# A change to a kernel

A Trainium2 kernel in Tile. Each change is traced through the code before it is run; then its result is given, and at the end why.

## The inputs

From the reference program:

~~~python
kernel_name = 'mk_sandwich_d2_jaxref_r4_1eff1b'
~~~

The reference program's inputs, by name, type and shape:

~~~text
L0_attn_x: float32 [8, 1024, 256]
L0_attn_Wq1: float32 [256, 256]
L0_attn_Wq2: float32 [256, 256]
L0_attn_Wk1: float32 [256, 256]
L0_attn_Wk2: float32 [256, 256]
L0_attn_Wv: float32 [256, 512]
L0_attn_Wo: float32 [512, 256]
L0_attn_lq1: float32 [16, 16]
L0_attn_lk1: float32 [16, 16]
L0_attn_lq2: float32 [16, 16]
L0_attn_lk2: float32 [16, 16]
L0_ffn_W1: float32 [1024, 256]
L0_ffn_b1: float32 [1024]
L0_ffn_W2: float32 [256, 1024]
L0_ffn_b2: float32 [256]
L1_attn_W1: float32 [256, 512]
L1_attn_b1: float32 [512]
L1_attn_W2: float32 [256, 256]
L1_attn_b2: float32 [256]
L1_attn_conv_shared_weight: float32 [16, 15]
L1_ffn_gate_w: float32 [16, 256]
L1_ffn_gate_b: float32 [16]
L1_ffn_We1: float32 [16, 256, 128]
L1_ffn_be1: float32 [16, 128]
L1_ffn_We2: float32 [16, 128, 256]
L1_ffn_be2: float32 [16, 256]
L1_ffn_We3: float32 [16, 256, 128]
L1_ffn_be3: float32 [16, 128]
L1_ffn_ws1: float32 [256, 256]
L1_ffn_bs1: float32 [256]
L1_ffn_ws2: float32 [256, 256]
L1_ffn_bs2: float32 [256]
L1_ffn_ws3: float32 [256, 256]
L1_ffn_bs3: float32 [256]
~~~

## The kernel

This version passes the check below. Parts that the changes do not touch are left out, as marked.

~~~python
import math
from contextlib import ExitStack
import concourse.bass as bass
import concourse.tile as tile
from concourse import mybir
from concourse.bass import ds
from concourse.masks import make_causal_mask, make_identity
from concourse._compat import with_exitstack
F32 = mybir.dt.float32
BF16 = mybir.dt.bfloat16
F32R = mybir.dt.float32r
I32 = mybir.dt.int32
# ... lines 13 to 15 left out
AX = mybir.AxisListType
PSUM = bass.MemoryType.PSUM
P = 128
# ... lines 19 to 31 left out
):
    nc = tc.nc
    B, T, D = x.shape
    NB = T // P
    ND = D // P
    H, HD = lq1.shape
# ... lines 38 to 42 left out
    TAPS = cw.shape[1]
    PAD = TAPS // 2
    E = gate_w.shape[0]
    NG = 4
    TG = 512
    GB = TG // P
    NGRP = T // TG
    const = ctx.enter_context(tc.tile_pool(name="const", bufs=1))
    small = ctx.enter_context(tc.tile_pool(name="small", bufs=3))
    dram = ctx.enter_context(tc.tile_pool(name="dram", bufs=1, space=bass.MemoryType.DRAM))
    x1 = dram.tile([B, T, D], F32, name="x1")
    f1d = dram.tile([P, ND, FF], F32, name="f1d")
    f2d = dram.tile([P, NF, D], F32, name="f2d")
    wall = dram.tile([E, P, 3 * D + 2], F32, name="wall")
    zd = dram.tile([B * T, D], F32, name="zd")
    xnd = [dram.tile([2 * T, D], F32, name=f"xnd{g}") for g in range(B // 2)]
    yd = [dram.tile([4 * T + (E - 1) * P, D], F32, name=f"yd{k}") for k in range(2)]
# ... lines 60 to 62 left out
    nc.vector.tensor_copy(ident16, ident)
    causal = const.tile([P, P], F32, name="causal")
    make_causal_mask(nc, causal, mask_val=NEG)
    causal16 = const.tile([P, P], BF16, name="causal16")
    nc.vector.tensor_copy(causal16, causal)
    ones = const.tile([P, P], F32, name="ones")
# ... lines 69 to 74 stand in the diff
        rstd = small.tile([P, n], F32, tag=f"rstd{tag}", name="rstd")
        nc.gpsimd.tensor_tensor(rstd, ve, nhalf[:, :n], ALU.pow)
        return rstd
    def ln_transposed(xb, n0, dst, c0, work, psum, xn_tag="xn", psum_tag="pt", xn_bufs=None):
        st = small.tile([P, GB, 6], F32, tag="lnst", name="lnst")
        mv = small.tile([P, GB, 2], F32, tag="lnmv", name="lnmv")
        for n in range(GB):
            nc.vector.bn_stats(st[:, n, :], xb[:, n0 + n, :])
        for n in range(GB):
            nc.vector.bn_aggr(mv[:, n, :], st[:, n, :])
        rstd = inv_std(mv[:, :, 1], GB, "ln")
        xn = work.tile([P, GB, D], F32, tag=xn_tag, name="xn", bufs=xn_bufs)
        for n in range(GB):
            nc.vector.tensor_scalar(
                xn[:, n, :], xb[:, n0 + n, :], mv[:, n, 0:1], rstd[:, n : n + 1],
                ALU.subtract, ALU.mult,
            )
        for dc in range(ND):
            pt = psum.tile([P, TG], F32, tag=psum_tag, name="pt")
            for n in range(GB):
                nc.tensor.transpose(
                    pt[:, n * P : (n + 1) * P], xn[:, n, dc * P : (dc + 1) * P], ident
                )
            if dc % 2 == 0:
                nc.scalar.copy(dst[:, dc, c0 : c0 + TG], pt)
            else:
                nc.vector.tensor_copy(dst[:, dc, c0 : c0 + TG], pt)
    def ln_halves(xb, n0, hi, lo, work, psum):
        st = small.tile([P, GB, 6], F32, tag="lnst", name="lnst")
        mv = small.tile([P, GB, 2], F32, tag="lnmv", name="lnmv")
# ... lines 105 to 108 left out
        rstd = inv_std(mv[:, :, 1], GB, "ln")
        xn = work.tile([P, GB, D], F32, tag="xn", name="xn")
# ... lines 111 to 115 left out
        for dc in range(ND):
            pt = psum.tile([P, TG], F32, tag="pt", name="pt")
# ... lines 118 to 123 left out
    def add_normed(y, xs, work, store=None):
        st = small.tile([P, 6], F32, tag="arst", name="arst")
        nc.vector.bn_stats(st, y)
        mv = small.tile([P, 2], F32, tag="armv", name="armv")
        nc.vector.bn_aggr(mv, st)
        rstd = inv_std(mv[:, 1:2], 1, "ar")
        yn = work.tile([P, D], F32, tag="yn", name="yn")
        nc.vector.tensor_scalar(yn, y, mv[:, 0:1], rstd, ALU.subtract, ALU.mult)
        nc.gpsimd.tensor_tensor(xs, xs, yn, ALU.add)
        if store is not None:
            nc.sync.dma_start(store, xs)
    nrow = NF + C1.shape[1] // P + 2 * E + 2 * (ws1.shape[1] // P)
    biasT = const.tile([P, nrow], F32, name="biasT")
    col = {}
    with ExitStack() as L:
        wp = L.enter_context(tc.tile_pool(name="attn_w", bufs=1))
        p1 = L.enter_context(tc.tile_pool(name="attn_1", bufs=1))
        p2 = L.enter_context(tc.tile_pool(name="attn_2", bufs=2))
# ... lines 142 to 145 left out
        NQ = H // 2
# ... lines 147 to 151 left out
        scale = 1.0 / math.sqrt(HD)
# ... lines 153 to 167 left out
        for dc in range(ND):
# ... lines 169 to 197 left out
        def bias_columns():
# ... lines 199 to 211 left out
            pt = pm_tile("pt")
            nc.tensor.transpose(pt[:, :nrow], rows, ident[:nrow, :nrow])
            nc.vector.tensor_copy(biasT, pt[:, :nrow])
        now, waiting, count = [0], [], [0]
        def lazily(fn, columns, first, due):
            count[0] += 1
            waiting.append((now[0] + due, count[0], now[0] + first, columns, fn))
        def catch_up(room):
            for item in sorted(waiting):
                due, _, first, columns, fn = item
                if first <= now[0] and (due <= now[0] or columns <= room):
                    waiting.remove(item)
# ... lines 224 to 226 left out
        def ln_group(b, g):
# ... lines 228 to 231 left out
            st = small.tile([P, GB, 6], F32, tag="lnst", name="lnst")
            mv = small.tile([P, GB, 2], F32, tag="lnmv", name="lnmv")
            rstd = []
# ... lines 235 to 251 left out
            xnT = p2.tile([P, ND, TG], F32, tag="xnT", bufs=4, name="xnT")
            xnTs[b, g] = xnT
            for dc in range(ND):
                pt = pm_tile("pt")
# ... lines 256 to 261 left out
        def values(b, n):
            V = p2.tile([P, H, VD], F32, tag="V", bufs=16, name="V")
            pv = pm_tile("pv")
            for dc in range(ND):
                nc.tensor.matmul(
                    pv, xnTs[b, n // GB][:, dc, (n % GB) * P : (n % GB + 1) * P],
                    WV[:, dc, :, :].rearrange("p h v -> p (h v)"),
                    start=(dc == 0), stop=(dc == ND - 1),
                )
            nc.scalar.copy(V.rearrange("p h v -> p (h v)"), pv)
            nc.gpsimd.memset(V[:, :, VC:VD], 1.0)
            Vs[b, n] = V
            yield
        compact = {}
        def queries_keys(b, a):
# ... lines 277 to 279 left out
            for g in range(NGRP):
                w = TG // 2 if g == 0 else TG
                for W, C in ((WK, KC), (WQ, QC)):
                    raw = p2.tile([P, TG], F32, tag="raw", bufs=1, name="raw")
# ... lines 284 to 314 left out
        def max_rows(b, c):
# ... lines 316 to 321 left out
            pt = pm_tile("pt")
# ... lines 323 to 327 left out
            M = p2.tile([P, T], F32R, tag="M", name="M")
            for m in range(4):
                for s in range(2):
                    r0 = (2 * m + s) * NB
# ... lines 332 to 363 left out
                pt = pm_tile("pt")
# ... lines 365 to 386 left out
            mv = small.tile([P, 2], F32, tag="armv", name="armv")
            rstd = []
            def stats():
                st = small.tile([P, 6], F32, tag="arst", name="arst")
# ... lines 391 to 394 left out
            def add():
                nc.vector.tensor_scalar(y, y, mv[:, 0:1], rstd[0], ALU.subtract, ALU.mult)
                nc.gpsimd.tensor_tensor(xr, xr, y, ALU.add)
                nc.sync.dma_start(x1[b, i * P : (i + 1) * P, :], xr)
            lazily(stats, 600, 1, 3)
            yield
        def ternary(W, dst, tag):
# ... lines 402 to 404 left out
            hs = small.tile([P, 1], F32, tag=f"ths{tag}", bufs=1, name="tern_hs")
# ... lines 406 to 431 left out
            def signs(n):
                w = load(n)
                lo = p2.tile([P, 2 * P], F32, tag="tlo", bufs=1, name="tern_lo")
                wt = p2.tile([P, 2 * P], F32, tag="tt", bufs=1, name="tern_t")
# ... lines 436 to 440 left out
            wt = signs(0)
            yield
            for n, (r, c) in enumerate(src):
                pt = pm_tile("pt")
# ... lines 445 to 451 left out
                if n + 1 < len(src):
                    wt = signs(n + 1)
# ... lines 454 to 473 left out
        NS_ = len(blocks)
# ... lines 475 to 481 left out
        def max_scores(u):
            b, c = order[u // NS_]
            i, k0, w = units[u % NS_]
            Q, KH, KL = quads[b, c][:3]
# ... lines 486 to 512 left out
        def exponentials(t):
            b, c = order[t // NS_]
            g, kb = blocks[t % NS_]
            Q, KH, KL, M = quads[b, c]
# ... lines 517 to 546 left out
        def products(t, es):
# ... lines 548 to 550 left out
            last = GB * (g + 1) - 1
            if kb == 0:
                accs[t // NS_, g] = ps_v.tile([P, TG], F32, tag="acc", name="acc")
            acc = accs[t // NS_, g]
# ... lines 555 to 564 left out
        def combine(n, g):
# ... lines 566 to 569 left out
            pt = pm_tile("pt")
# ... lines 571 to 603 left out
        for b in range(B):
            n0 = b * NQ
# ... lines 606 to 632 left out
        for k, (W, dst) in enumerate(((F1, f1d), (F2, f2d))):
            spread(later(ternary, W, dst, k), free[18 * k : 18 * k + 18])
        total = NQT * NS_
        with tc.manual_schedule():
# ... lines 637 to 639 left out
            while t <= max(plan) or waiting:
# ... lines 641 to 654 left out
    xpool = ctx.enter_context(tc.tile_pool(name="x", bufs=1))
    X = []
    for b in range(B):
        xb = xpool.tile([P, NB, D], F32, tag=f"x{b}", name=f"x{b}")
        X.append(xb)
    def load_x(b):
        half = NB // 2
        for h in range(2):
            nc.scalar.dma_start(
                X[b][:, h * half : (h + 1) * half, :],
                x1[b, h * half * P : (h + 1) * half * P, :].rearrange("(n p) d -> p n d", p=P),
            )
    load_x(0)
    lw = ctx.enter_context(tc.tile_pool(name="late_w", bufs=1))
    FB2 = lw.tile([P, D], F32, name="FB2")
    nc.sync.dma_start(FB2, fb2.partition_broadcast(P))
    C1s = lw.tile([P, ND, 2 * D], F32, name="C1s")
# ... lines 672 to 684 stand in the diff
    S2 = lw.tile([P, NS, D], F32, name="S2")
    EB2 = lw.tile([E + 1, D], F32, name="EB2")
    GBs = lw.tile([P, E], F32, name="GBs")
    gw = lw.tile([E, D], F32, name="gw")
    gwT = lw.tile([P, ND, E], F32, name="gwT")
    def load_experts():
# ... lines 691 to 695 left out
        nc.gpsimd.dma_start(GBs, gate_b.partition_broadcast(P))
        nc.gpsimd.dma_start(gw, gate_w)
    with ExitStack() as L:
        p1 = L.enter_context(tc.tile_pool(name="ffn_1", bufs=1))
        p2 = L.enter_context(tc.tile_pool(name="ffn_2", bufs=2))
        p3 = L.enter_context(tc.tile_pool(name="ffn_3", bufs=3))
        ps_t = L.enter_context(tc.tile_pool(name="fps_t", bufs=2, space=PSUM))
        ps_h = L.enter_context(tc.tile_pool(name="fps_h", bufs=2, space=PSUM))
        ps_y = L.enter_context(tc.tile_pool(name="fps_y", bufs=2, space=PSUM))
        F1T = p1.tile([P, ND, FF], F32R, name="F1T")
# ... lines 706 to 710 left out
        for b in range(B):
            if b == 1:
                load_experts()
            for g in range(NGRP):
# ... lines 715 to 717 left out
                py = [ps_y.tile([P, 2, D], F32, tag=f"py{j}", name="py") for j in range(2)]
                for f in range(NF):
                    ph = ps_h.tile([P, TG], F32, tag="ph", name="ph")
                    for dc in range(ND):
                        for half in (xh, xl):
                            nc.tensor.matmul(
                                ph, F1T[:, dc, f * P : (f + 1) * P], half[:, dc, :],
                                start=(dc == 0 and half is xh),
                                stop=(dc == ND - 1 and half is xl),
                            )
                    fb = biasT[:, col["f1"] + f : col["f1"] + f + 1]
                    gl = p2.tile([P, TG], F32, tag="gl", name="gl")
                    nc.scalar.activation(gl, ph, AF.Gelu, bias=fb, scale=1.0)
                    hh = p3.tile([P, TG], F32R, tag="hh", name="hh")
                    nc.scalar.activation(hh, ph, AF.Gelu, bias=fb, scale=1.0)
                    hl = p3.tile([P, TG], F32R, tag="hl", name="hl")
                    nc.vector.tensor_tensor(hl, gl, hh.bitcast(F32), ALU.subtract)
                    for n in range(GB):
                        for half in (hh, hl):
                            nc.tensor.matmul(
                                py[n // 2][:, n % 2, :],
                                half[:, n * P : (n + 1) * P], F2T[:, f, :],
                                start=(f == 0 and n % 2 == 0 and half is hh),
                                stop=(f == NF - 1 and half is hl),
                                skip_group_check=True,
                            )
                for n in range(GB):
                    y = p2.tile([P, D], F32, tag="y", name="y")
# ... lines 746 to 817 stand in the diff
        LT = 2 * NT // P + E - 1
        EG = E // NG
        pt = ps_t.tile([P, TG], F32, tag="pt", name="pt")
        for dc in range(ND):
            nc.tensor.transpose(
                pt[:, dc * E : (dc + 1) * E], gw[:, dc * P : (dc + 1) * P], ident[:E, :E]
            )
        nc.vector.tensor_copy(gwT.rearrange("p c e -> p (c e)"), pt[:, : ND * E])
        tri = p1.tile([P, NG, NG], F32, name="tri")
# ... lines 827 to 829 left out
        rev = p1.tile([P, E], F32, name="rev")
        for e in range(E):
            nc.vector.memset(rev[:, e : e + 1], float(E - e))
        ahead = p1.tile([P, P], F32, name="ahead")
        nc.gpsimd.affine_select(
            out=ahead, in_=ones, compare_op=ALU.is_gt, fill=0.0, base=0,
            pattern=[[1, P]], channel_multiplier=-1,
        )
        def ramp(n, step, base, each, name):
            i = p1.tile([P, n], I32, name=f"{name}_i")
            nc.gpsimd.iota(i, pattern=[[step, n]], base=base, channel_multiplier=each)
            f = p1.tile([P, n], F32, name=name)
            nc.vector.tensor_copy(f, i)
            return f
        cols = ramp(P, 1, 0, 0, "cols")
        rows128 = ramp(NGB, P, 0, 0, "rows128")
# ... lines 846 to 894 stand in the diff
                    nc.tensor.matmul(
                        pl[:, n * E : (n + 1) * E],
                        xnT[:, dc, n * P : (n + 1) * P], gwT[:, dc, :],
                        start=(dc == 0), stop=(dc == ND - 1),
                    )
            lg = pl[:, : GB * E].rearrange("p (n e) -> p n e", e=E)
            def t(shape, tag):
                return p2.tile(shape, F32, tag=f"g_{tag}", name=f"g_{tag}")
            nm = t([P, GB], "nm")
            nc.vector.tensor_reduce(nm, lg, AX.X, ALU.max, negate=True)
            orig = t([P, GB, E], "orig")
            nc.vector.tensor_tensor(orig, lg, bc(nm, E), ALU.add)
            nc.scalar.activation(orig, orig, AF.Exp)
            yield
            hs = [None] * NS
            hs[0] = shared(xnT, 0)
            sm = t([P, GB], "sm")
            nc.vector.tensor_reduce(sm, orig, AX.X, ALU.add)
            rs = t([P, GB], "rs")
            nc.vector.reciprocal(rs, sm)
# ... lines 915 to 921 left out
            hi, lo = t([P, GB, E // 2], "hi"), t([P, GB, E // 2], "lo")
# ... lines 923 to 933 left out
            sg = gs.unsqueeze(3).to_broadcast([P, GB, NG, NG])
# ... lines 935 to 949 left out
            for r in range(2):
# ... lines 951 to 957 left out
                nc.vector.tensor_reduce(mx, pr, AX.X, ALU.max)
                nc.vector.tensor_tensor(pr, pr, bc(mx, E), ALU.is_equal)
                if r == 0:
                    nc.vector.scalar_tensor_tensor(sc, pr, NEG, sc, ALU.mult, ALU.add)
                yield
            p0, p1_ = (G["pick"][r][:, s * GB : (s + 1) * GB, :] for r in range(2))
            both = G["M"][:, s * GB : (s + 1) * GB, :]
            nc.vector.tensor_tensor(both, p0, p1_, ALU.add)
            cb = t([P, GB, E + 1], "cb")
            nc.vector.memset(cb[:, :, E : E + 1], 1.0)
            nc.vector.tensor_tensor(cb[:, :, :E], both, orig, ALU.mult)
            wp = t([P, GB, E], "wp")
            for r, pr in enumerate((p0, p1_)):
                nc.vector.tensor_tensor(wp, pr, orig, ALU.mult)
                nc.vector.tensor_reduce(
                    G["w"][r][:, s * GB : (s + 1) * GB], wp, AX.X, ALU.add
                )
            yield
            yield
# ... lines 977 to 983 stand in the diff
                tok = slice(n * P, (n + 1) * P)
                py = ps_y.tile([P, 512], F32, tag="py", name="py")
                for j in range(NS):
                    nc.tensor.matmul(
# ... lines 988 to 994 stand in the diff
                if n % 2 == 1:
                    yield
        def shared(xnT, j):
            ps = []
            for W in (S1, S3):
                ph = ps_h.tile([P, TG], F32, tag="ph", name="ph")
                for dc in range(ND):
                    nc.tensor.matmul(
                        ph, W[:, dc, j * P : (j + 1) * P], xnT[:, dc, :],
                        start=(dc == 0), stop=(dc == ND - 1),
# ... lines 1005 to 1013 stand in the diff
            return hT
        def route(g, G):
            M = G["M"]
            def t(shape, tag, dt=F32):
                pool = p1 if dt == F32 else p2
                return pool.tile(shape, dt, tag=f"r_{tag}", name=f"r_{tag}")
            pr = ps_h.tile([P, 2, NGB * E], F32, tag="ph", name="pr")
            mf = M.rearrange("p n e -> p (n e)")
            nc.tensor.matmul(pr[:, 0, :], ones, mf, start=True, stop=True)
            nc.tensor.matmul(pr[:, 1, :], ahead, mf, start=True, stop=True)
            tot, run = t([P, NGB, E], "tot"), t([P, NGB, E], "run")
            nc.scalar.copy(tot, pr[:, 0, :].rearrange("p (n e) -> p n e", e=E))
# ... lines 1026 to 1032 stand in the diff
            yield
            cmp = t([P, E, NGB], "cmp")
            nc.vector.tensor_tensor(
                cmp, a[:, NGB - 1, :].unsqueeze(2).to_broadcast([P, E, NGB]),
                rows128.unsqueeze(1).to_broadcast([P, E, NGB]), ALU.is_gt,
            )
            nt = t([P, E], "nt")
            nc.vector.tensor_reduce(nt, cmp, AX.X, ALU.add)
            e, d = nt, 1
            while d < E:
                n = t([P, E], f"tiles{d}")
                nc.vector.tensor_copy(n[:, :d], e[:, :d])
# ... lines 1045 to 1057 stand in the diff
            nc.vector.tensor_tensor(nt, e, nt, ALU.subtract)
            nc.vector.tensor_scalar_mul(nt, nt, float(P))
            nc.vector.tensor_tensor(run, a, tot, ALU.subtract)
            nc.vector.tensor_tensor(
                run, run, nt.unsqueeze(1).to_broadcast([P, NGB, E]), ALU.add
            )
            nc.vector.tensor_tensor(
                run, run, pr[:, 1, :].rearrange("p (n e) -> p n e", e=E), ALU.add
            )
            yield
            pos = t([P, 2, NGB], "pos")
            for r in range(2):
                nc.vector.tensor_tensor(tot, G["pick"][r], run, ALU.mult)
                nc.vector.tensor_reduce(pos[:, r, :], tot, AX.X, ALU.add)
            G["pos"] = t([P, 2, NGB], "posu", U32)
            nc.vector.tensor_copy(G["pos"], pos)
            yield
            ipos, ilo = t([P, 2 * NGB], "ipos", I32), t([P, 2 * NGB], "ilo", I32)
            nc.vector.tensor_copy(ipos, pos.rearrange("p r n -> p (r n)"))
            hi, lo = t([P, 2 * NGB], "rhi"), t([P, 2 * NGB], "rlo")
            nc.vector.tensor_scalar(ilo, ipos, P - 1, None, ALU.bitwise_and)
            nc.vector.tensor_copy(lo, ilo)
            nc.vector.tensor_tensor(hi, pos.rearrange("p r n -> p (r n)"), lo, ALU.subtract)
# ... lines 1081 to 1087 stand in the diff
                    A, cols.unsqueeze(1).to_broadcast([P, k8, P]),
                    bc(lo[:, k0 : k0 + k8], P), ALU.is_equal,
                )
                yield
                C = p2.tile([P, k8, LT], F32, tag="r_C", name="r_C")
                nc.vector.tensor_tensor(
                    C, cols[:, :LT].unsqueeze(1).to_broadcast([P, k8, LT]),
                    bc(hi[:, k0 : k0 + k8], LT), ALU.is_equal,
                )
                m0 = k0 % NGB
                nc.vector.tensor_tensor(C, C, bc(number[:, m0 : m0 + k8], LT), ALU.mult)
                for k in range(k8):
                    nc.tensor.matmul(
                        pi[:, :LT], A[:, k, :], C[:, k, :],
                        start=(k0 + k == 0), stop=(k0 + k == 2 * NGB - 1),
                    )
                yield
            G["token"] = t([P, LT], "token", U32)
            nc.vector.tensor_copy(G["token"], pi[:, :LT])
# ... lines 1107 to 1119 stand in the diff
        def turn(g, i):
            xs = tiles[g, i][0]
            pt = ps_t.tile([P, TG], F32, tag="pt", name="pt")
            for dc in range(ND):
# ... lines 1124 to 1130 stand in the diff
            xT, wt = tiles[g, i]
            ph = ps_h.tile([P, 2, D], F32, tag="ph", name="ph")
            for m in range(2):
                for dc in range(ND):
                    k = (m * ND + dc) * P
                    nc.tensor.matmul(
# ... lines 1137 to 1145 stand in the diff
            tiles[g, i][0] = hT
        def outer(g, i):
            hT, wt = tiles.pop((g, i))
            py = ps_y.tile([P, 512], F32, tag="py", name="py")
            nc.tensor.matmul(py[:, :D], hT, wt[:, 2 * D : 3 * D], start=True, stop=True)
            y = p1.tile([P, D], F32, tag="ty", bufs=3, name="ty")
            nc.scalar.copy(y, py[:, :D])
            nc.scalar.dma_start(yd[g % 2][i * P : (i + 1) * P, :], y)
        def collect(g, n, last):
# ... lines 1155 to 1161 stand in the diff
                    bounds_check=LT * P - 1, oob_is_err=False,
                )
                rows.append(y)
            z = p1.tile([P, D], F32, tag="gz", bufs=3, name="gz")
            t0 = (g * NGB + n) * P
            nc.sync.dma_start(z, zd[t0 : t0 + P, :])
            yield
            for r in range(2):
                nc.vector.scalar_tensor_tensor(
                    z, rows[r], G["w"][r][:, n : n + 1], z, ALU.mult, ALU.add
                )
            st = small.tile([P, 6], F32, tag="arst", name="arst")
            nc.vector.bn_stats(st, z)
            mv = small.tile([P, 2], F32, tag="armv", name="armv")
            nc.vector.bn_aggr(mv, st)
            rstd = inv_std(mv[:, 1:2], 1, "ar")
            yield
            nc.vector.tensor_scalar(z, z, mv[:, 0:1], rstd, ALU.subtract, ALU.mult)
            b, nb = divmod(g * NGB + n, NB)
            xs = X[b][:, nb, :]
            (nc.vector if last else nc.gpsimd).tensor_tensor(xs, xs, z, ALU.add)
            nc.sync.dma_start(out[b, nb * P : (nb + 1) * P, :], xs)
        def collected(g, last=False):
            its = [collect(g, n, last) for n in range(NGB)]
            for k in range(NGB + 2):
                for n in (k - 2, k - 1, k):
                    if 0 <= n < NGB:
                        next(its[n], None)
                yield
# ... lines 1191 to 1220 stand in the diff
    'L0_ffn_W1', 'L0_ffn_b1', 'L0_ffn_W2', 'L0_ffn_b2',
    'L1_attn_W1', 'L1_attn_b1', 'L1_attn_W2', 'L1_attn_b2', 'L1_attn_conv_shared_weight',
    'L1_ffn_gate_w', 'L1_ffn_gate_b', 'L1_ffn_We1', 'L1_ffn_be1', 'L1_ffn_We2', 'L1_ffn_be2',
    'L1_ffn_We3', 'L1_ffn_be3', 'L1_ffn_ws1', 'L1_ffn_bs1', 'L1_ffn_ws2', 'L1_ffn_bs2',
    'L1_ffn_ws3', 'L1_ffn_bs3',
]
def _build(inputs):
# ... lines 1228 to 1230 left out
    from concourse import mybir as _mybir
    nc = _bacc.Bacc("TRN2", target_bir_lowering=False, num_devices=1)
    arrays, args = {}, []
    for name in _INS:
        a = _np.ascontiguousarray(inputs[name])
        arrays[f"in_{name}_dram"] = a
        args.append(
            nc.dram_tensor(
                f"in_{name}_dram", a.shape, _mybir.dt.from_np(a.dtype), kind="ExternalInput"
            ).ap()
        )
    shape = arrays["in_L0_attn_x_dram"].shape
# ... lines 1243 to 1255 left out
~~~

## The check

Each version is built for the chip and then run in the instruction-level simulator with its race detector on. The run must end, and the outputs must be finite and agree with the reference within bounds. A version can fail by a data race, a semaphore race, a deadlock, NaN or inf, wrong values, a read of memory that it has not written, or a refusal by the build. The simulator fills memory that was never written with NaN and refuses most reads of bytes that still belong to an earlier tile. Tile gives a tile its slot at its first write; tiles of one tag take their slots in the order in which the code first writes them, while other ready work may be reordered; a deadlock over slots is found when the kernel is built.

## Change 1, to the kernel above

~~~diff
--- before.py
+++ after.py
@@ -69,6 +69,31 @@
     nc.vector.memset(ones, 1.0)
     nhalf = const.tile([P, H], F32, name="nhalf")
     nc.vector.memset(nhalf, -0.5)
+    NH = cw.shape[0]
+    WB = 2 * P
+    skew_rows = dram.tile([NH, P * WB], F32, name="skew")
+    skewed = bass.AP(
+        tensor=skew_rows.tensor, offset=skew_rows.offset + P - 1,
+        ap=[[WB - 1, P], [P * WB, NH], [1, P]],
+    )
+    with tc.tile_pool(name="filters", bufs=1) as fp:
+        fw = fp.tile([NH, TAPS], F32, name="fw")
+        nc.sync.dma_start(fw, cw)
+        fm = fp.tile([NH, 1], F32, name="fm")
+        nc.vector.tensor_reduce(fm, fw, AX.X, ALU.max, negate=True)
+        fs = fp.tile([NH, 1], F32, name="fs")
+        nc.scalar.activation(fw, fw, AF.Exp, bias=fm, scale=1.0)
+        nc.vector.tensor_reduce(fs, fw, AX.X, ALU.add)
+        nc.vector.reciprocal(fs, fs)
+        fg = fp.tile([NH, WB], F32, name="fg")
+        nc.vector.memset(fg, 0.0)
+        for k in range(TAPS):
+            c = P - 1 + PAD - k
+            nc.vector.tensor_scalar(fg[:, c : c + 1], fw[:, k : k + 1], fs, None, ALU.mult)
+        nc.sync.dma_start(
+            skew_rows.rearrange("h (p w) -> h p w", w=WB),
+            fg.unsqueeze(1).to_broadcast([NH, P, WB]),
+        )
     def inv_std(var, n, tag):
         ve = small.tile([P, n], F32, tag=f"ve{tag}", name="ve")
         nc.gpsimd.tensor_scalar(ve, var, EPS, 1.0, ALU.add, ALU.mult)
@@ -672,13 +697,23 @@
     nc.sync.dma_start(C1s, C1.rearrange("(c p) e -> p c e", p=P))
     C2s = lw.tile([P, ND, D], F32, name="C2s")
     nc.sync.dma_start(C2s, C2.rearrange("(c p) e -> p c e", p=P))
-    CB2 = lw.tile([P, D], F32, name="CB2")
-    nc.sync.dma_start(CB2, cb2.partition_broadcast(P))
-    filt = lw.tile([P, ND, TAPS], F32, name="filt")
-    rep = D // cw.shape[0]
-    for h in range(cw.shape[0]):
-        ac, r0 = divmod(h * rep, P)
-        nc.sync.dma_start(filt[r0 : r0 + rep, ac, :], cw[h].partition_broadcast(rep))
+    band = lw.tile([P, cw.shape[0], P], F32, name="band")
+    nc.sync.dma_start(band, skewed)
+    ones_r2 = lw.tile([2, P], F32R, name="ones_r2")
+    nc.vector.tensor_copy(ones_r2, ones[:2, :])
+    CB1r = lw.tile([2, 2 * D], F32R, name="CB1r")
+    CB2r = lw.tile([2, D], F32R, name="CB2r")
+    for k, (bias, r) in enumerate(((cb1, CB1r), (cb2, CB2r))):
+        n = bias.shape[0]
+        with tc.tile_pool(name=f"bias{k}", bufs=1) as bp:
+            raw = bp.tile([1, n], F32, name="cbraw")
+            nc.sync.dma_start(raw, bias.rearrange("(o n) -> o n", o=1))
+            hi = bp.tile([1, n], F32R, name="cbhi")
+            nc.vector.tensor_copy(hi, raw)
+            lo = bp.tile([1, n], F32R, name="cblo")
+            nc.vector.tensor_tensor(lo, raw, hi.bitcast(F32), ALU.subtract)
+            nc.sync.dma_start(r[0:1, :].bitcast(F32), hi.bitcast(F32))
+            nc.sync.dma_start(r[1:2, :].bitcast(F32), lo.bitcast(F32))
     S1 = lw.tile([P, ND, ws1.shape[1]], F32, name="S1")
     S3 = lw.tile([P, ND, ws1.shape[1]], F32, name="S3")
     NS = ws2.shape[0] // P
@@ -746,72 +781,11 @@
                     nc.vector.tensor_add(y, py[n // 2][:, n % 2, :], FB2)
                     add_normed(y, X[b][:, g * GB + n, :], p2)
     with ExitStack() as L:
-        p1 = L.enter_context(tc.tile_pool(name="conv_1", bufs=1))
-        p2 = L.enter_context(tc.tile_pool(name="conv_2", bufs=2))
-        ps_t = L.enter_context(tc.tile_pool(name="cps_t", bufs=2, space=PSUM))
-        ps_h = L.enter_context(tc.tile_pool(name="cps_h", bufs=4, space=PSUM))
-        ps_y = L.enter_context(tc.tile_pool(name="cps_y", bufs=2, space=PSUM))
-        fm = p1.tile([P, ND], F32, name="fm")
-        nc.vector.tensor_reduce(fm, filt, AX.X, ALU.max)
-        nc.vector.tensor_tensor(
-            filt, filt, fm.unsqueeze(2).to_broadcast([P, ND, TAPS]), ALU.subtract
-        )
-        nc.scalar.activation(filt, filt, AF.Exp)
-        nc.vector.tensor_reduce(fm, filt, AX.X, ALU.add)
-        fr = p1.tile([P, ND], F32, name="fr")
-        nc.vector.reciprocal(fr, fm)
-        nc.vector.tensor_tensor(
-            filt, filt, fr.unsqueeze(2).to_broadcast([P, ND, TAPS]), ALU.mult
-        )
-        def cbias(e):
-            return biasT[:, col["c1"] + e : col["c1"] + e + 1]
-        for b in range(B):
-            xc = p2.tile([P, ND, T + 2 * PAD], F32, tag="xc", name="xc")
-            nc.gpsimd.memset(xc[:, :, :PAD], 0.0)
-            nc.gpsimd.memset(xc[:, :, PAD + T :], 0.0)
-            for g in range(NGRP):
-                xnT = p2.tile([P, ND, TG], F32, tag="xnT", name="xnT")
-                ln_transposed(X[b], g * GB, xnT, 0, p2, ps_t)
-                for a in range(ND):
-                    halves = []
-                    for e in (ND + a, a):
-                        ph = ps_h.tile([P, TG], F32, tag="ph", name="ph")
-                        for dc in range(ND):
-                            nc.tensor.matmul(
-                                ph, C1s[:, dc, e * P : (e + 1) * P], xnT[:, dc, :],
-                                start=(dc == 0), stop=(dc == ND - 1),
-                            )
-                        halves.append(ph)
-                    sg = p2.tile([P, TG], F32, tag="sg", name="sg")
-                    nc.scalar.activation(sg, halves[0], AF.Sigmoid, bias=cbias(ND + a), scale=1.0)
-                    nc.vector.scalar_tensor_tensor(
-                        xc[:, a, PAD + g * TG : PAD + (g + 1) * TG],
-                        halves[1], cbias(a), sg, ALU.add, ALU.mult,
-                    )
-            acc = p2.tile([P, ND, T], F32, tag="acc", name="acc")
-            for a in range(ND):
-                nc.vector.tensor_scalar_mul(acc[:, a, :], xc[:, a, 0:T], filt[:, a, 0:1])
-                for k in range(1, TAPS):
-                    nc.vector.scalar_tensor_tensor(
-                        acc[:, a, :], xc[:, a, k : k + T], filt[:, a, k : k + 1], acc[:, a, :],
-                        ALU.mult, ALU.add,
-                    )
-            for n in range(NB):
-                py = ps_y.tile([P, 512], F32, tag="py", name="py")
-                for a in range(ND):
-                    nc.tensor.matmul(
-                        py[:, :D], acc[:, a, n * P : (n + 1) * P], C2s[:, a, :],
-                        start=(a == 0), stop=(a == ND - 1),
-                    )
-                y = p2.tile([P, D], F32, tag="y", name="y")
-                nc.vector.tensor_add(y, py[:, :D], CB2)
-                add_normed(y, X[b][:, n, :], p2)
-    with ExitStack() as L:
-        p1 = L.enter_context(tc.tile_pool(name="moe_1", bufs=1))
-        p2 = L.enter_context(tc.tile_pool(name="moe_2", bufs=2))
-        ps_t = L.enter_context(tc.tile_pool(name="mps_t", bufs=2, space=PSUM))
-        ps_h = L.enter_context(tc.tile_pool(name="mps_h", bufs=3, space=PSUM))
-        ps_y = L.enter_context(tc.tile_pool(name="mps_y", bufs=3, space=PSUM))
+        p1 = L.enter_context(tc.tile_pool(name="last_1", bufs=1))
+        p2 = L.enter_context(tc.tile_pool(name="last_2", bufs=2))
+        ps_t = L.enter_context(tc.tile_pool(name="lps_t", bufs=2, space=PSUM))
+        ps_h = L.enter_context(tc.tile_pool(name="lps_h", bufs=3, space=PSUM))
+        ps_y = L.enter_context(tc.tile_pool(name="lps_y", bufs=3, space=PSUM))
         NT = 2 * T
         NGB = NT // P
         NGT = B * T // NT
@@ -846,49 +820,156 @@
         number = ramp(NGB, P, 0, 1, "number")
         def bc(a, n):
             return a.unsqueeze(2).to_broadcast([P, a.shape[1], n])
-        groups = {}
-        def gate(g):
-            G = groups[g] = {
-                "pick": [p2.tile([P, NGB, E], F32, tag=f"pick{r}", name="pick") for r in range(2)],
-                "w": [
-                    p2.tile([P, NGB], F32, tag=f"w{r}", bufs=3, name="w") for r in range(2)
-                ],
-                "M": p2.tile([P, NGB, E], F32, tag="M", name="M"),
-            }
-            for s in range(NGB // GB):
-                yield from gate_part(g, G, s)
-            yield from route(g, G)
-        def gate_part(g, G, s):
-            n0 = g * NGB + s * GB
-            b, nb = divmod(n0, NB)
-            xb = X[b]
+        def layer_stats(xb, n0):
             st = small.tile([P, GB, 6], F32, tag="lnst", name="lnst")
             mv = small.tile([P, GB, 2], F32, tag="lnmv", name="lnmv")
             for n in range(GB):
-                nc.vector.bn_stats(st[:, n, :], xb[:, nb + n, :])
+                nc.vector.bn_stats(st[:, n, :], xb[:, n0 + n, :])
             for n in range(GB):
                 nc.vector.bn_aggr(mv[:, n, :], st[:, n, :])
-            rstd = inv_std(mv[:, :, 1], GB, "ln")
-            yield
+            return mv, inv_std(mv[:, :, 1], GB, "ln")
+        def layer_norm(xb, n0, mv, rstd):
             xn = p2.tile([P, GB, D], F32, tag="xn", name="xn")
             for n in range(GB):
                 nc.vector.tensor_scalar(
-                    xn[:, n, :], xb[:, nb + n, :], mv[:, n, 0:1], rstd[:, n : n + 1],
+                    xn[:, n, :], xb[:, n0 + n, :], mv[:, n, 0:1], rstd[:, n : n + 1],
                     ALU.subtract, ALU.mult,
                 )
-            nc.sync.dma_start(
-                xnd[g][s * TG : (s + 1) * TG, :].rearrange("(n p) d -> p n d", p=P), xn
-            )
-            yield
-            xnT = p2.tile([P, ND, TG], F32, tag="xnT", name="xnT")
+            return xn
+        def turned(xn, dst):
             for dc in range(ND):
                 pt = ps_t.tile([P, TG], F32, tag="pt", name="pt")
                 for n in range(GB):
                     nc.tensor.transpose(
                         pt[:, n * P : (n + 1) * P], xn[:, n, dc * P : (dc + 1) * P], ident
                     )
-                nc.scalar.copy(xnT[:, dc, :], pt)
-                yield
+                nc.scalar.copy(dst[:, dc, :], pt)
+                yield
+        normed = {}
+        def conv_norm(b):
+            xnT = normed[b] = p2.tile([P, ND, T], F32, tag="cxT", name="cxT")
+            for g in range(NGRP):
+                mv, rstd = layer_stats(X[b], g * GB)
+                yield
+                xn = layer_norm(X[b], g * GB, mv, rstd)
+                yield
+                yield from turned(xn, xnT[:, :, g * TG : (g + 1) * TG])
+        inner_ = P - 2 * PAD
+        windows = []
+        while not windows or windows[-1][2] < T:
+            o0 = windows[-1][2] if windows else 0
+            i0 = min(max(0, o0 - PAD), T - P)
+            windows.append((i0, o0, T if i0 == T - P else i0 + P - PAD))
+        gated = [p1.tile([P, D // 32, 4, 16], F32, name=f"gated{k}") for k in range(3)]
+        for t_ in gated:
+            nc.gpsimd.memset(t_, 0.0)
+        def conv(b, after):
+            xnT = normed.pop(b)
+            cT = p1.tile([P, ND, T], F32, tag="cT", name="cT")
+            NW = len(windows)
+            ys = {}
+            def gate_columns(w):
+                i0 = windows[w][0]
+                ph = ps_h.tile([P, 2, D], F32, tag="ph", name="ph")
+                pf = ph.rearrange("p s d -> p (s d)")
+                for dc in range(ND):
+                    nc.tensor.matmul(
+                        pf, xnT[:, dc, i0 : i0 + P], C1s[:, dc, :], start=(dc == 0), stop=False
+                    )
+                nc.tensor.matmul(pf, ones_r2, CB1r, start=False, stop=True)
+                sg = p2.tile([P, D], F32, tag="sg", name="sg")
+                nc.scalar.activation(sg, ph[:, 1, :], AF.Sigmoid)
+                nc.vector.tensor_tensor(
+                    gated[w % 3][:, :, 0::3, :],
+                    ph[:, 0, :].rearrange("p (q s c) -> p q s c", s=2, c=16),
+                    sg.rearrange("p (q s c) -> p q s c", s=2, c=16), ALU.mult,
+                )
+            def taps(w):
+                i0, o0, o1 = windows[w]
+                xg = gated[w % 3].rearrange("p q s c -> p q (s c)")
+                pc = ps_y.tile([P, ND, D], F32, tag="py", name="pc")
+                for a in range(ND):
+                    for i in range(2):
+                        for j in range(4):
+                            q = 4 * a + j
+                            nc.tensor.matmul(
+                                pc[32 * j : 32 * j + 32, a, : o1 - o0],
+                                xg[:, q, 32 * i : 32 * i + 32],
+                                band[:, 2 * q + i, o0 - i0 : o1 - i0],
+                                start=(i == 0), stop=(i == 1),
+                            )
+                nc.scalar.copy(cT[:, :, o0:o1], pc[:, :, : o1 - o0])
+            def project_(n):
+                py = ps_y.tile([P, 512], F32, tag="py", name="py")
+                for a in range(ND):
+                    nc.tensor.matmul(
+                        py[:, :D], cT[:, a, n * P : (n + 1) * P], C2s[:, a, :],
+                        start=(a == 0), stop=False,
+                    )
+                nc.tensor.matmul(py[:, :D], ones_r2, CB2r, start=False, stop=True)
+                y = p1.tile([P, D], F32, tag="cy", bufs=3, name="cy")
+                nc.scalar.copy(y, py[:, :D])
+                ys[n] = [y]
+            def moments(n):
+                st = small.tile([P, 6], F32, tag="arst", name="arst")
+                nc.vector.bn_stats(st, ys[n][0])
+                mv = small.tile([P, 2], F32, tag="armv", name="armv")
+                nc.vector.bn_aggr(mv, st)
+                ys[n] += [mv, inv_std(mv[:, 1:2], 1, "ar")]
+            def add(n):
+                y, mv, rstd = ys.pop(n)
+                nc.vector.tensor_scalar(y, y, mv[:, 0:1], rstd, ALU.subtract, ALU.mult)
+                nc.gpsimd.tensor_tensor(X[b][:, n, :], X[b][:, n, :], y, ALU.add)
+            ready = [
+                [n for n in range(NB) if (windows[w - 1][2] if w else 0) < (n + 1) * P <= windows[w][2]]
+                for w in range(NW)
+            ]
+            queue = []
+            for k in range(NW + 6):
+                if k < NW:
+                    gate_columns(k)
+                next(after, None)
+                yield
+                if 0 <= k - 2 < NW:
+                    taps(k - 2)
+                for it in list(queue):
+                    it[1] += 1
+                    (moments if it[1] == 1 else add)(it[0])
+                    if it[1] == 2:
+                        queue.remove(it)
+                if 0 <= k - 3 < NW:
+                    for n in ready[k - 3]:
+                        project_(n)
+                        queue.append([n, 0])
+                yield
+            assert not queue
+        groups = {}
+        def gates(b):
+            g = b * T // NT
+            if b * T % NT == 0:
+                new_group(g)
+            for s in range(NGRP):
+                yield from gate_part(g, groups[g], (b * T % NT) // TG + s)
+        def new_group(g):
+            groups[g] = {
+                "pick": [p2.tile([P, NGB, E], F32, tag=f"pick{r}", name="pick") for r in range(2)],
+                "w": [
+                    p2.tile([P, NGB], F32, tag=f"w{r}", bufs=3, name="w") for r in range(2)
+                ],
+                "M": p1.tile([P, NGB, E], F32, tag="M", name="M"),
+            }
+        def gate_part(g, G, s):
+            n0 = g * NGB + s * GB
+            b, nb = divmod(n0, NB)
+            mv, rstd = layer_stats(X[b], nb)
+            yield
+            xn = layer_norm(X[b], nb, mv, rstd)
+            nc.sync.dma_start(
+                xnd[g][s * TG : (s + 1) * TG, :].rearrange("(n p) d -> p n d", p=P), xn
+            )
+            yield
+            xnT = p1.tile([P, ND, TG], F32, tag="xnT", name="xnT")
+            yield from turned(xn, xnT)
             pl = ps_t.tile([P, TG], F32, tag="pt", name="pl")
             for n in range(GB):
                 for dc in range(ND):
@@ -977,7 +1058,7 @@
             pc = ps_t.tile([P, TG], F32, tag="pt", name="pc")
             for n in range(GB):
                 nc.tensor.transpose(pc[: E + 1, n * P : (n + 1) * P], cb[:, n, :], ident)
-            cbT = p2.tile([E + 1, TG], F32, tag="cbT", name="cbT")
+            cbT = p1.tile([E + 1, TG], F32, tag="cbT", name="cbT")
             nc.scalar.copy(cbT, pc[: E + 1, :])
             yield
             for n in range(GB):
@@ -988,7 +1069,7 @@
                         py[:, :D], hs[j][:, tok], S2[:, j, :], start=(j == 0), stop=False
                     )
                 nc.tensor.matmul(py[:, :D], cbT[:, tok], EB2, start=False, stop=True)
-                z = p1.tile([P, D], F32, tag="z", bufs=3, name="z")
+                z = p1.tile([P, D], F32, tag="z", bufs=2, name="z")
                 nc.scalar.copy(z, py[:, :D])
                 t0 = (g * NGB + s * GB + n) * P
                 nc.scalar.dma_start(zd[t0 : t0 + P, :], z)
@@ -1005,9 +1086,9 @@
                     )
                 ps.append(ph)
             b1, b3 = col["s1"] + j, col["s3"] + j
-            sl = p2.tile([P, TG], F32, tag="sl", name="sl")
+            sl = p1.tile([P, TG], F32, tag="sl", name="sl")
             nc.scalar.activation(sl, ps[0], AF.Silu, bias=biasT[:, b1 : b1 + 1], scale=1.0)
-            hT = p2.tile([P, TG], F32, tag=f"hs{j}", name="hs")
+            hT = p1.tile([P, TG], F32, tag=f"hs{j}", name="hs")
             nc.vector.scalar_tensor_tensor(
                 hT, ps[1], biasT[:, b3 : b3 + 1], sl, ALU.add, ALU.mult
             )
@@ -1026,7 +1107,7 @@
             yield
             a, d = tot, 1
             while d < NGB:
-                n = t([P, NGB, E], f"sum{d}")
+                n = t([P, NGB, E], "sum0" if d in (1, 4) else "sum1")
                 nc.vector.tensor_copy(n[:, :d, :], a[:, :d, :])
                 nc.vector.tensor_tensor(n[:, d:, :], a[:, d:, :], a[:, : NGB - d, :], ALU.add)
                 a, d = n, 2 * d
@@ -1045,13 +1126,14 @@
                 nc.vector.tensor_tensor(n[:, d:], e[:, d:], e[:, : E - d], ALU.add)
                 e, d = n, 2 * d
             yield
-            tc_ = t([P, LT, E], "tc")
-            nc.vector.tensor_tensor(
-                tc_, cols[:, :LT].unsqueeze(2).to_broadcast([P, LT, E]),
-                e.unsqueeze(1).to_broadcast([P, LT, E]), ALU.is_ge,
-            )
             te = t([P, LT], "te")
-            nc.vector.tensor_reduce(te, tc_, AX.X, ALU.add)
+            for i0 in range(0, LT, NGB):
+                n = min(NGB, LT - i0)
+                nc.vector.tensor_tensor(
+                    cmp[:, :n, :], cols[:, i0 : i0 + n].unsqueeze(2).to_broadcast([P, n, E]),
+                    e.unsqueeze(1).to_broadcast([P, n, E]), ALU.is_ge,
+                )
+                nc.vector.tensor_reduce(te[:, i0 : i0 + n], cmp[:, :n, :], AX.X, ALU.add)
             G["expert"] = t([P, LT], "expert", I32)
             nc.vector.tensor_scalar(G["expert"], te, float(E - 1), None, ALU.min)
             yield
@@ -1081,7 +1163,7 @@
             nc.vector.tensor_scalar_mul(hi, hi, 1.0 / P)
             yield
             pi = ps_y.tile([P, 512], F32, tag="py", name="pi")
-            k8 = 8
+            k8 = 4
             for k0 in range(0, 2 * NGB, k8):
                 A = p2.tile([P, k8, P], F32, tag="r_A", name="r_A")
                 nc.vector.tensor_tensor(
@@ -1107,13 +1189,13 @@
         tiles = {}
         def fetch(g, i):
             G = groups[g]
-            xs = p1.tile([P, D], F32, tag="xs", bufs=6, name="xs")
+            xs = p1.tile([P, D], F32, tag="xs", bufs=4, name="xs")
             nc.gpsimd.indirect_dma_start(
                 out=xs, out_offset=None, in_=xnd[g],
                 in_offset=bass.IndirectOffsetOnAxis(ap=G["token"][:, i : i + 1], axis=0),
                 bounds_check=NT - 1, oob_is_err=False,
             )
-            wt = p1.tile([P, wall.shape[2]], F32, tag="wt", bufs=6, name="wt")
+            wt = p1.tile([P, wall.shape[2]], F32, tag="wt", bufs=4, name="wt")
             e = nc.sync.value_load(G["expert"][0:1, i : i + 1], min_val=0, max_val=E - 1)
             nc.sync.dma_start(wt, wall[ds(e, 1), :, :].rearrange("o p f -> p (o f)"))
             tiles[g, i] = [xs, wt]
@@ -1124,7 +1206,7 @@
                 nc.tensor.transpose(
                     pt[:, dc * P : (dc + 1) * P], xs[:, dc * P : (dc + 1) * P], ident
                 )
-            xT = p1.tile([P, D], F32, tag="xT", bufs=3, name="xT")
+            xT = p1.tile([P, D], F32, tag="xT", bufs=2, name="xT")
             nc.scalar.copy(xT, pt[:, :D])
             tiles[g, i][0] = xT
         def inner(g, i):
@@ -1137,9 +1219,9 @@
                         ph[:, m, :P], wt[:, k : k + P], xT[:, dc * P : (dc + 1) * P],
                         start=(dc == 0), stop=(dc == ND - 1),
                     )
-            sl = p1.tile([P, P], F32, tag="tsl", bufs=3, name="tsl")
+            sl = p1.tile([P, P], F32, tag="tsl", bufs=2, name="tsl")
             nc.scalar.activation(sl, ph[:, 0, :P], AF.Silu, bias=wt[:, 3 * D : 3 * D + 1], scale=1.0)
-            hT = p1.tile([P, P], F32, tag="thT", bufs=3, name="thT")
+            hT = p1.tile([P, P], F32, tag="thT", bufs=2, name="thT")
             nc.vector.scalar_tensor_tensor(
                 hT, ph[:, 1, :P], wt[:, 3 * D + 1 : 3 * D + 2], sl, ALU.add, ALU.mult
             )
@@ -1155,7 +1237,7 @@
             G = groups[g]
             rows = []
             for r in range(2):
-                y = p1.tile([P, D], F32, tag=f"gy{r}", bufs=3, name="gy")
+                y = p1.tile([P, D], F32, tag=f"gy{r}", bufs=2, name="gy")
                 nc.gpsimd.indirect_dma_start(
                     out=y, out_offset=None, in_=yd[g % 2],
                     in_offset=bass.IndirectOffsetOnAxis(ap=G["pos"][:, r, n : n + 1], axis=0),
@@ -1191,30 +1273,57 @@
         def finish(it):
             for _ in it:
                 pass
+        def routed(g):
+            yield from route(g, groups[g])
+            ahead_ = 3
+            for i in range(ahead_):
+                fetch(g, i)
+                yield
+            for i in range(-2, LT):
+                if 0 <= i < LT - ahead_:
+                    fetch(g, i + ahead_)
+                if i + 2 < LT:
+                    turn(g, i + 2)
+                if 0 <= i + 1 < LT:
+                    inner(g, i + 1)
+                if i >= 0:
+                    outer(g, i)
+                yield
+        def weave(*streams):
+            todo = [[0, n, it] for it, n in streams]
+            while todo:
+                s = min(todo, key=lambda s: s[0] / s[1])
+                s[0] += 1
+                if next(s[2], todo) is todo or s[0] == s[1]:
+                    todo.remove(s)
+        NEVER = iter(())
         with tc.manual_schedule():
-            finish(gate(0))
-            FETCH = 4
-            for g in range(NGT):
-                for i in range(FETCH):
-                    fetch(g, i)
-                nxt = gate(g + 1) if g + 1 < NGT else iter(())
-                prev = collected(g - 1) if g > 0 else iter(())
-                for i in range(-2, LT):
-                    if FETCH <= i + FETCH < LT and i >= 0:
-                        fetch(g, i + FETCH)
-                    if i + 2 < LT:
-                        turn(g, i + 2)
-                    if 0 <= i + 1 < LT:
-                        inner(g, i + 1)
-                    if i >= 0:
-                        outer(g, i)
-                    for _ in range(2 if i % 4 else 1):
-                        next(nxt, None)
-                    if i >= 6 and i % 2 == 0:
-                        next(prev, None)
-                finish(nxt)
-                finish(prev)
-            finish(collected(NGT - 1, last=True))
+            for _ in conv_norm(0):
+                pass
+            rt, per = {}, 2 * len(windows) + 12
+            for b in range(B + 1):
+                streams = []
+                after = conv_norm(b + 1) if b + 1 < B else NEVER
+                if b < B:
+                    streams.append((conv(b, after), per))
+                if b > 0:
+                    streams.append((gates(b - 1), 34))
+                if b >= 3:
+                    g = (b - 3) // 2
+                    if b % 2 == 1:
+                        rt[g] = routed(g)
+                    streams.append((rt[g], 34))
+                if b >= 5 and b % 2 == 1:
+                    streams.append((collected((b - 5) // 2), NGB + 2))
+                weave(*streams)
+                for _ in after:
+                    pass
+            for it in rt.values():
+                for _ in it:
+                    pass
+            weave((routed(NGT - 1), 68), (collected(NGT - 2), NGB + 2))
+            for _ in collected(NGT - 1, last=True):
+                pass
 _INS = [
     'L0_attn_x', 'L0_attn_Wq1', 'L0_attn_Wq2', 'L0_attn_Wk1', 'L0_attn_Wk2', 'L0_attn_Wv',
     'L0_attn_Wo', 'L0_attn_lq1', 'L0_attn_lk1', 'L0_attn_lq2', 'L0_attn_lk2',
~~~

### Trace

1. Diff in order.
- Top: DRAM `skew`, the hand AP `skewed`, pool `filters` (`fw`, `fm`, `fs`, `fg`).
- Late weights: `band`, `ones_r2`, `CB1r` and `CB2r` replace `CB2` and `filt`; pools `bias0` and `bias1`.
- The conv and MoE phases are merged. PSUM is `lps_t` 2, `lps_h` 3, `lps_y` 3. New generators include `conv_norm`, `conv` and `gates`.
- `M`, `xnT`, `cbT`, `sl` and `hs` move to `p1`; `z` gets 2 bufs.
- `route`: tags `sum0`/`sum1`, `cmp` reused, `k8` 8 to 4.
- `xs` and `wt` go from 6 to 4 bufs; `xT`, `tsl`, `thT` and `gy` drop to 2.
- Schedule: `routed`, `weave`, and a loop over `b` with step budgets.

2. Sizes. `C1s` is `[P, ND, 2*D]` and a `[P, 2, D]` fp32 PSUM tile should be one bank, so D = 256 and ND = 2. `cmp[:, :n, :]` is `[P, n, NGB]` beside `[P, n, E]`, so E = NGB. The names `"sum0" if d in (1, 4)` suit d = 1, 2, 4, 8, so NGB = 16, T = 1024, E = 16, LT = 32 + 15 = 47. Cross-check: the old loop gave `gate` 2 or 1 steps in each of 49 trips, about 86, which suits four gate parts plus a route. T = 1024 holds together.

3. Filter. Does `skewed` give the right band? Element (p, h, m) is at 127 + 255p + 32768h + m, which is row p, column 127 + m - p. `fg` column `P - 1 + PAD - k` holds tap k, so p = m - PAD + k, the convolution's input. Columns run from 0 to 254, inside 256. The `memset` fills the rest. The values are right. Whether the hand AP is tracked against the write of `skew_rows` depends on the shared `.tensor`; both use the same tensor, and a whole attention phase lies between them. Some risk remains.

4. Bias rows. `ones_r2` is [2, 128] and `CB1r` is [2, 512]; both rows are written by DMA from `hi` and `lo` before use. `pf` is 512 fp32, one bank. The group starts at `dc == 0` and stops on the bias matmul. The sum hi + lo is the bias.

5. `gated`. `0::3` on an axis of 4 picks 0 and 3. For i = 0 the 32 columns are data and then zero; for i = 1, zero and then data. Two matmuls sum into `pc[32 * j : 32 * j + 32, a, ...]`. Does a `start` harm another group? The Trainium skill (PSUM) says that `first_mm` clears bits over bank × quadrant, not data. The four j groups of one a are open together but lie in different quadrants (`32 * j`); those of a = 0 end before those of a = 1 begin, and a = 0 data only stays put. No harm.

6. Reuse of `gated`: at trip k, `gate_columns(k)` writes slot k % 3 and `taps(k - 2)` reads another; slot k % 3 was last read by `taps(k - 3)` a trip earlier. The last window has i0 = T - P and o1 = T. The `queue`: last `project_` at k = NW + 2, `moments` NW + 3, `add` NW + 4, below NW + 6. The conv budget `2 * len(windows) + 12` equals its two yields per trip. PSUM totals 2 + 3 + 3 = 8 banks.

7. `M` with one buffer: `new_group(1)` falls at b = 3, beside `routed(0)`. `mf` is read in the first step of `route`, while `both` is written many steps into `gate_part`. Code order is therefore read, then write.

8. Budgets. `weave` removes a stream when `next(...)` is exhausted or `s[0] == s[1]`. Does `routed(g)` finish in 34 + 34 = 68 steps? Yields of `route`: after the `tot` copy 1; after the sums 2; after the tile-count loop 3; after `expert` 4; after `run` 5; after `pos` 6; after the scaling of `hi` 7. Then `for k0 in range(0, 2 * NGB, k8)` has two yields a trip: 32 / 4 = 8 trips, 16 yields. The total is 23. At the old `k8 = 8` it would be 15.

9. `routed` then adds 3 fetch yields (26) and 49 for `range(-2, LT)`: 75 in all. With 15 it would be 67, inside 68. So 68 steps stop the generator at yield 29 + i = 68, i = 39. Trips 40 to 46 are left over.

10. What is held there? After trip 39: fetched up to tile 42, `turn` up to 41, `inner` up to 40, `outer` up to 39. Tiles (0, 40), (0, 41) and (0, 42) still need their `wt` in `outer`. That is three of the four `wt` slots.

11. When do the leftovers run? Only in `for it in rt.values()`, after the whole `b` loop. Does another group fetch first? At b = 5, `rt[1] = routed(1)` runs 34 steps: 23 for `route`, then `fetch(1, 0)`, `fetch(1, 1)`, `fetch(1, 2)`. This needs B at least 6 (`B // 2` pairs). The branch `if b >= 5` exists only for such a B, and the `w` tag with 3 bufs with alternating `yd[g % 2]` also suits more than two groups. With B = 4 the leftovers would run before `routed(1)` and nothing would clash.

12. Slots: `fetch(1, 0)` takes the fourth `wt`. `fetch(1, 1)` needs one whose readers are done. (0, 40) to (0, 42) are released only by `outer` calls written much later; (1, 0) is released by `outer(1, 0)`, written after `fetch(1, 2)`. Could `outer(0, 40)` be moved ahead? Its `py` tile is first written after all the `py` tiles of b = 5 and later, including those of `outer(1, 0)`, which comes after the blocked fetches in the code. `transpose` and `pt` tiles for (0, 42) sit behind in the same way. A fetch waits on `outer(0, 40)`, whose `py` is behind work that waits on the fetch: a cycle.

13. Remaining places. `collected(0)` at b = 5 would also read `yd[0]` before tiles 40 to 46 are stored, possibly unwritten rows if routing fills that many tiles. That is met only if the build succeeds. `gates` has 34 steps for two parts; 12 yields a part are printed and others may stand in omitted lines, so that budget cannot be closed. The full SBUF total cannot be formed.

14. Weighing: the certain fault, given B of 6 or more, is the `routed` budget of 68 against 75 yields, which strands three `wt` tiles in a four-slot tag. The `yd` read and the `skewed` tracking are met later. The forecast is a slot deadlock, found at build.

Verdict before the run: it deadlocks (chance of passing: 17 in 100).

### Result

The version deadlocked.

~~~text
DeadlockException: Deadlock detected!
Tile wt_48810 (needed by I-48820, InstDMACopy from kernel.py::1200) is waiting for a slot of tag 'wt' (without tag= or offset=, a tile's tag is its name) of pool 'last_1' (bufs=4); all of that tag's slots are held by wt_47626, wt_47660, wt_47694, wt_48746.
Tile xT_48957 (needed by I-48958, InstTensorCopy from kernel.py::1210) is waiting for a slot of tag 'xT' (without tag= or offset=, a tile's tag is its name) of pool 'last_1' (bufs=2); all of that tag's slots are held by xT_47708, xT_48928.
If the tiles on a line above must be live at the same time, raise bufs= for their tag or give some of them another tag.
  line 1362, in kernel: nc, arrays = _build(inputs)
  line 1357, in _build: with _tile.TileContext(nc) as tc:
~~~

## Trying a fix

Steps 8 to 12 of the trace found this: 75 yields against 34 + 34 steps. `wt_47626`, `wt_47660` and `wt_47694` fit tiles (0, 40) to (0, 42), `wt_48746` fits (1, 0), and `wt_48810` is the blocked `fetch(1, 1)`. The final `routed(NGT - 1), 68` has the same shortfall and nothing resumes it.

~~~diff
--- before.py
+++ after.py
@@ -1313,5 +1313,5 @@
                     if b % 2 == 1:
                         rt[g] = routed(g)
-                    streams.append((rt[g], 34))
+                    streams.append((rt[g], 38))
                 if b >= 5 and b % 2 == 1:
                     streams.append((collected((b - 5) // 2), NGB + 2))
@@ -1322,5 +1322,5 @@
                 for _ in it:
                     pass
-            weave((routed(NGT - 1), 68), (collected(NGT - 2), NGB + 2))
+            weave((routed(NGT - 1), 76), (collected(NGT - 2), NGB + 2))
             for _ in collected(NGT - 1, last=True):
                 pass
~~~

Two turns of 38 give 76 steps for 75 yields, so every `outer` of a group is written before the next group fetches, and the last group is also completed. Four `wt` and two `xT` slots then cover each trip. No tile grows. The remaining risks are the 34-step cap of `gates`, whose yields partly lie in left-out lines, the `skewed` access, and numerical or memory faults that the build stop hid. Chance of passing: 80 in 100.

The patched version passed the check.

The pass confirms that the build no longer runs out of slots and that outputs agree with the reference; the patched version was not run on a chip. It cures the fault and gives up no part of the change; besides completing the last group, only the interleaving shifts. Neither hunk was tested alone, so the 76 rests on the count. Dropping one of the two `yield` lines in the `k0` loop would give 67 steps, inside the old budgets.

## Why change 1 failed

The deciding rules are that inside `tc.manual_schedule()` each engine issues its instructions in the order written, and, from the check's description, that tiles of one tag are first written in code order. A slot is freed only after its tile's last access, for `wt` the read in `outer`, and here `weave` leaves that reader for the loop over `rt.values()`, behind the next group's fetches. More `wt` slots alone would not complete the final group.

Before the change nothing cut a group off. The loop over `range(-2, LT)` ran to its end for each `g`, and `finish(nxt)` and `finish(prev)` drained what was interleaved with it.

On a chip. The build stops while the instructions are being ordered, so no program exists and nothing reaches a chip.

The trace in hindsight. Steps 8 to 12 decided it, by the real cause, and their counts recompute. Step 11 inferred B from `if b >= 5`, and the deadlock supports it. Of the two tags that the message names, step 12 followed only `wt`; the message adds the `xT` shortage, for which step 10's `turn` up to 41 and `inner` up to 40 already imply one of the two held tiles. Step 13's early read of `yd[0]` cannot arise in the patched version, where 76 steps finish the group first. The trace did not name the final `weave((routed(NGT - 1), 68), ...)`; its effect was not run by itself. The patched version keeps `skewed`, which settles that doubt for the simulator only. It also keeps the `gates` budget of 34, whose count rests on left-out lines.

To carry over. When generators are interleaved under step budgets that cut them off, count their yields against the budgets, again after any change to their yields or to a loop's trips, such as `k8`, and count which pool slots a cut-off generator still holds when the next one on the same tags starts.
